# A change to a kernel

A Trainium2 kernel in Tile for eight cores. Each change is traced through the code before it is run; then its result is given, and at the end why.

## The inputs

From the reference program:

~~~python
kernel_name = 'mk_seq_preln_d1_jaxref_r4_333e51'
~~~

The reference program's inputs, by name, type and shape, before any split over the cores:

~~~text
L0_attn_u: bfloat16 [8, 1024, 256]
L0_attn_W_in: bfloat16 [2088, 256]
L0_attn_conv_w: bfloat16 [544, 1, 4]
L0_attn_conv_b: bfloat16 [544]
L0_attn_dt_bias: bfloat16 [8]
L0_attn_A_log: bfloat16 [8]
L0_attn_D_param: bfloat16 [8]
L0_attn_ln_gamma: bfloat16 [512]
L0_attn_ln_beta: bfloat16 [512]
L0_attn_W_gate: bfloat16 [512, 512]
L0_attn_b_gate: bfloat16 [512]
L0_attn_W_out: bfloat16 [256, 1024]
L0_ffn_W_fc: bfloat16 [1024, 256]
L0_ffn_ln_w: bfloat16 [1024]
L0_ffn_ln_b: bfloat16 [1024]
L0_ffn_W_proj: bfloat16 [256, 1024]
~~~

## The kernel

This version passes the check below.

~~~python
import contextlib
import concourse.bass as bass
from concourse import mybir
from concourse.kernels.custom_comms.operand import get_peer_info
from concourse.libnrt import ArmIdentity
BF = mybir.dt.bfloat16
F32 = mybir.dt.float32
ALU = mybir.AluOpType
AF = mybir.ActivationFunctionType
P = 128
T = 1024
NT = 8
D = 256
DI = 512
H = 8
N = 16
HID = 1024
PIECES = (2, 2, 1, 1, 1, 1)
def input_shard_spec():
    return {"L0_attn_u": (("core_a", "core_b", "hbm"), None, None)}
def kernel(tc, ins, outs):
    nc = tc.nc
    V, S, G, PE, SP = nc.vector, nc.scalar, nc.gpsimd, nc.tensor, nc.sync
    MM = PE.matmul
    u = ins["L0_attn_u"]
    W_in = ins["L0_attn_W_in"]
    conv_w = ins["L0_attn_conv_w"]
    conv_b = ins["L0_attn_conv_b"]
    out = outs[0]
    X = mybir.AxisListType.X
    with contextlib.ExitStack() as es:
        per = es.enter_context(tc.sbuf_pool(name="per", bufs=1))
        wk = es.enter_context(tc.sbuf_pool(name="wk", bufs=2))
        psm = es.enter_context(tc.psum_pool(name="psm", bufs=1))
        early = contextlib.ExitStack()
        pa = early.enter_context(tc.sbuf_pool(name="pa", bufs=1))
        wk3 = early.enter_context(tc.sbuf_pool(name="wk3", bufs=3))
        BANKS = {"g": 2, "x": 2, "y": 2, "s": 1, "t": 1}
        def bank(shape, dt, tag):
            return psm.tile(shape, dt, name=tag, bufs=BANKS[tag])
        def pt(name, shape, dt=BF):
            return per.tile(shape, dt, name=name)
        def pe_(name, shape, dt=BF):
            return pa.tile(shape, dt, name=name)
        def row(ap1d):
            return ap1d.unsqueeze(0).broadcast_to((P, ap1d.shape[0]))
        S.preload_act_table_set("natural_log_exp_and_others")
        U = pt("U", [P, NT, D])
        for q in range(4):
            SP.dma_start(out=U[:, q * 2:(q + 1) * 2, :], in_=u[0, q * 256:(q + 1) * 256, :].rearrange("(i p) d -> p i d", p=P))
        WbT = pe_("WbT", [P, 2, 48])
        SP.dma_start_transpose(out=WbT[:], in_=W_in[2040:2088, :])
        WxT = pe_("WxT", [P, 2, DI])
        SP.dma_start_transpose(out=WxT[:], in_=W_in[1536:2048, :])
        brow = pe_("brow", [P, 40])
        V.memset(brow[:].bitcast(F32), 0.0)
        S.dma_start(out=brow[0:1, 32:40], in_=ins["L0_attn_dt_bias"][:].unsqueeze(0))
        S.dma_start(out=brow[0:1, 0:32], in_=conv_b[DI:DI + 32].unsqueeze(0))
        cwbc = pe_("cwbc", [P, 32, 4])
        S.dma_start(out=cwbc[:].rearrange("p c k -> p (c k)"), in_=row(conv_w[DI:DI + 32, 0, :].rearrange("c k -> (c k)")))
        alog = pt("alog", [P, H])
        S.dma_start(out=alog[:], in_=row(ins["L0_attn_A_log"][:]))
        cw = pe_("cw", [P, 4, 4])
        S.dma_start(out=cw[:], in_=conv_w[0:DI, 0, :].rearrange("(b p) k -> p b k", p=P))
        cb = pe_("cb", [P, 4])
        S.dma_start(out=cb[:], in_=conv_b[0:DI].rearrange("(b p) -> p b", p=P))
        dpar = pt("dpar", [P, H])
        S.dma_start(out=dpar[:], in_=row(ins["L0_attn_D_param"][:]))
        WzT = pe_("WzT", [P, 2, 1024])
        SP.dma_start_transpose(out=WzT[:, :, DI:2 * DI], in_=W_in[DI:2 * DI, :])
        SP.dma_start_transpose(out=WzT[:, :, 0:DI], in_=W_in[0:DI, :])
        vr = pt("vr", [P, P])
        V.memset(vr[:].bitcast(F32), 0.0)
        r0 = 0
        for nm, n in (("L0_attn_ln_gamma", 4), ("L0_attn_ln_beta", 4), ("L0_attn_b_gate", 4), ("L0_ffn_ln_w", 8), ("L0_ffn_ln_b", 8)):
            SP.dma_start(out=vr[r0:r0 + n, :], in_=ins[nm][:].rearrange("(b p) -> b p", p=P))
            r0 += n
        WfT = pt("WfT", [P, 2, HID])
        SP.dma_start_transpose(out=WfT[:], in_=ins["L0_ffn_W_fc"][:, :])
        WpT = pt("WpT", [P, 8, D])
        SP.dma_start_transpose(out=WpT[:], in_=ins["L0_ffn_W_proj"][:, :])
        WgT = pt("WgT", [P, 4, DI])
        SP.dma_start_transpose(out=WgT[:], in_=ins["L0_attn_W_gate"][:, :])
        WoT = pt("WoT", [P, 8, D])
        SP.dma_start_transpose(out=WoT[:], in_=ins["L0_attn_W_out"][:, :])
        onesb = pt("onesb", [P, P])
        G.memset(onesb[:], 1.0)
        warm = bank([P, 4, P], F32, "g")
        for _ in range(20):
            MM(warm[:], onesb[:], onesb[:].unsqueeze(1).broadcast_to((P, 4, P)), start=True, stop=True)
        def keep_warm(n, tag):
            wt = bank([P, 4, P], F32, tag)
            for _ in range(n):
                MM(wt[:], onesb[:], onesb[:].unsqueeze(1).broadcast_to((P, 4, P)), start=True, stop=True)
        ident = pt("ident", [P, P])
        G.affine_select(ident[:], onesb[:], pattern=[[-1, P]], compare_op=ALU.is_equal, fill=0.0, base=0, channel_multiplier=1)
        epsb = pt("epsb", [P, 1], F32)
        G.memset(epsb[:], 1e-5)
        mhalf = pt("mhalf", [P, 4], F32)
        G.memset(mhalf[:], -0.5)
        zt = pt("zt", [P, 8])
        G.memset(zt[:].bitcast(F32), 0.0)
        onesf = pt("onesf", [P, P], F32)
        G.memset(onesf[:], 1.0)
        T80 = pe_("T80", [P, NT, 80])
        G.memset(T80[:].rearrange("p a b -> p (a b)").bitcast(F32), 0.0)
        tri = pe_("tri", [P, P], F32)
        G.affine_select(tri[:], onesf[:], pattern=[[1, P]], compare_op=ALU.is_ge, fill=0.0, base=0, channel_multiplier=-1)
        W4 = pe_("W4", [P, 2, 4, 32])
        hmask = pt("hmask", [P, H], F32)
        G.affine_select(hmask[:], onesf[:, 0:H], pattern=[[-N, H]], compare_op=ALU.is_ge, fill=0.0, base=0, channel_multiplier=1)
        G.affine_select(hmask[:], hmask[:], pattern=[[N, H]], compare_op=ALU.is_ge, fill=0.0, base=N - 1, channel_multiplier=-1)
        sel = []
        for nm, bases in (("selv", (0, 8)), ("selc", (64, 72))):
            parts = []
            for j, b0 in enumerate(bases):
                t = pt(f"{nm}{j}", [P, H], F32)
                G.affine_select(t[:], onesf[:, 0:H], pattern=[[-1, H]], compare_op=ALU.is_equal, fill=0.0, base=-b0, channel_multiplier=1)
                parts.append(t)
            G.tensor_tensor(parts[0][:], parts[0][:], parts[1][:], op=ALU.add)
            sel.append(parts[0])
        selv, selc = sel
        lsel = pt("lsel", [P, 2], F32)
        G.affine_select(lsel[:, 0:1], onesf[:, 0:1], pattern=[[0, 1]], compare_op=ALU.is_ge, fill=0.0, base=-64, channel_multiplier=1)
        G.affine_select(lsel[:, 1:2], onesf[:, 0:1], pattern=[[0, 1]], compare_op=ALU.is_ge, fill=0.0, base=15, channel_multiplier=-1)
        BC80 = pe_("BC80", [P, 2, NT, 64])
        G.memset(BC80[:].rearrange("p a b c -> p (a b c)").bitcast(F32), 0.0)
        bmask = pe_("bmask", [P, H, 64])
        G.tensor_copy(bmask[:], hmask[:].unsqueeze(2).broadcast_to((P, H, 64)))
        dI = pe_("dI", [P, H, P])
        G.tensor_tensor(dI[:], ident[:].unsqueeze(1).broadcast_to((P, H, P)), dpar[:].unsqueeze(2).broadcast_to((P, H, P)), op=ALU.mult)
        xnT = pe_("xnT", [P, 2, 3 + T])
        mv1 = pt("mv1", [P, NT, 2], F32)
        lv1 = pt("lv1", [P, NT], F32)
        rs1 = pt("rs1", [P, NT], F32)
        nm1 = pt("nm1", [P, 4], F32)
        xpT = pe_("xpT", [P, 4, 3 + T])
        mlpT = pt("mlpT", [P, 4, T])
        x0T = mlpT
        cwf = pe_("cwf", [P, 4, 4], F32)
        cbf = pe_("cbf", [P, 4], F32)
        diag = pe_("diag", [P, 4, 4, P])
        c3 = lambda name, dt=F32: per.tile([P, NT, H], dt, name=name)
        def mkdiag(lo_, hi_):
            for j in range(lo_, hi_):
                (G if j >= 8 else V).tensor_scalar(diag[:, j // 4, j % 4, :], ident[:], cwf[:, j // 4, j % 4:j % 4 + 1], None, op0=ALU.mult)
        def proj(wcol, Wt, hf, tag):
            pp = bank([P, 512], F32, tag)
            for dk in range(2):
                MM(pp[:], Wt[:, dk, wcol:wcol + P], xnT[:, dk, 3 + hf * 512:3 + (hf + 1) * 512], start=(dk == 0), stop=(dk == 1))
            return pp
        def xevac(b, hf, pp):
            dst = xpT[:, b, 3 + hf * 512:3 + (hf + 1) * 512]
            if b >= 1:
                V.tensor_copy(dst, pp[:])
                return
            with tc.issue_after(lins.ins):
                S.copy(dst, pp[:])
        man = contextlib.ExitStack()
        man.enter_context(tc.manual_schedule(engines={mybir.EngineType.DVE, mybir.EngineType.Activation}))
        V.memset(xnT[:, :, 0:3], 0.0)
        V.memset(xpT[:, :, 0:3], 0.0)
        aneg = per.tile([P, H], F32, name="aneg")
        xns = []
        def stats(i):
            st = wk.tile([P, 6], F32, name="bnst", bufs=4)
            V.bn_stats(st[:], U[:, i, :])
            return st
        def lnexp(sl_):
            S.activation(lv1[:, sl_], mv1[:, sl_, 1], AF.Ln, bias=epsb[:])
            S.activation(rs1[:, sl_], lv1[:, sl_], AF.Exp, scale=-0.5)
        def norm_act(i):
            xn = wk.tile([P, D], BF, name="xn", bufs=6)
            S.activation(xn[:], U[:, i, :], AF.Identity, scale=rs1[:, i:i + 1], bias=nm1[:, i:i + 1])
            return xn
        def norm_dve(i):
            xn = wk.tile([P, D], BF, name="xn", bufs=6)
            V.tensor_scalar(xn[:], U[:, i, :], mv1[:, i, 0:1], rs1[:, i:i + 1], op0=ALU.subtract, op1=ALU.mult)
            return xn
        sts = []
        for i in range(NT):
            sts.append(stats(i))
            if i in (1, 2, 3):
                V.bn_aggr(mv1[:, i - 1, :], sts[i - 1][:])
            if i == 3:
                V.bn_aggr(mv1[:, 3, :], sts[3][:])
                lnexp(slice(0, 4))
            if i in (5, 6):
                V.bn_aggr(mv1[:, i - 1, :], sts[i - 1][:])
            if i == 5:
                V.scalar_tensor_tensor(nm1[:], mv1[:, 0:4, 0], -1.0, rs1[:, 0:4], op0=ALU.mult, op1=ALU.mult)
                xns = [norm_act(0), norm_act(1)]
        V.bn_aggr(mv1[:, 6, :], sts[6][:])
        V.bn_aggr(mv1[:, 7, :], sts[7][:])
        lnexp(slice(4, 8))
        xns += [norm_act(2), norm_dve(3)]
        def xpose(tp, ii, xn):
            for dk in range(2):
                PE.transpose(tp[:, dk, ii * P:(ii + 1) * P], xn[:, dk * P:(dk + 1) * P], ident[:])
        tps = [bank([P, 2, 512], BF, "x") for _ in range(2)]
        for ii in range(4):
            xpose(tps[0], ii, xns[ii])
        V.tensor_copy(cwf[:], cw[:])
        V.tensor_copy(cbf[:], cb[:])
        mkdiag(8, 16)
        for ii in range(4):
            xpose(tps[1], ii, norm_dve(4 + ii))
        keep_warm(3, "y")
        S.copy(xnT[:, :, 3:515], tps[0][:])
        for dk in range(2):
            V.tensor_tensor(W4[:, dk, :, :], WbT[:, dk, 8:40].unsqueeze(1).broadcast_to((P, 4, 32)),
                            cwbc[:].rearrange("p c k -> p k c"), op=ALU.mult)
        V.tensor_copy(xnT[:, :, 515:1027], tps[1][:])
        mkdiag(0, 4)
        dtp = bank([P, NT, H], F32, "s")
        for i in range(NT):
            MM(dtp[:, i, :], onesb[:], brow[:, 32:40], start=True, stop=False)
            for dk in range(2):
                MM(dtp[:, i, :], xnT[:, dk, i * P + 3:i * P + 3 + P], WbT[:, dk, 40:48], start=False, stop=(dk == 1))
        S.activation(aneg[:], alog[:], AF.Exp)
        dtx = dtp[:]
        ab = c3("ab")
        S.activation(ab[:], dtx, AF.Abs)
        mkdiag(4, 8)
        ee = c3("ee")
        S.activation(ee[:], ab[:], AF.Exp, scale=-1.0)
        sl = c3("sl")
        S.activation(sl[:], ee[:], AF.Ln, bias=1.0)
        dt = c3("dt")
        V.scalar_tensor_tensor(dt[:], dtx, 0.0, sl[:], op0=ALU.max, op1=ALU.add)
        a = c3("a")
        V.scalar_tensor_tensor(a[:], dt[:], -1.0, aneg[:].unsqueeze(1).broadcast_to((P, NT, H)), op0=ALU.mult, op1=ALU.mult)
        dtc = c3("dtc")
        V.tensor_scalar(dtc[:], dt[:], 1e-19, None, op0=ALU.max)
        lnd = c3("lnd")
        S.activation(lnd[:], dtc[:], AF.Ln)
        cump = bank([P, 2, NT * H], F32, "y")
        MM(cump[:, 0, :], tri[:], a[:].rearrange("p c h -> p (c h)"), start=True, stop=True)
        MM(cump[:, 1, :], onesf[:], a[:].rearrange("p c h -> p (c h)"), start=True, stop=True)
        cum = cump[:, 0, :].rearrange("p (c h) -> p c h", h=H)
        tot = cump[:, 1, :].rearrange("p (c h) -> p c h", h=H)
        wv = c3("wv")
        V.tensor_tensor(wv[:], lnd[:], cum, op=ALU.subtract)
        V.tensor_copy(T80[:, :, 0:8], cum)
        V.tensor_copy(T80[:, :, 64:72], wv[:])
        V.tensor_tensor(T80[:, :, 8:16], cum, T80[:, :, 0:8], op=ALU.subtract)
        V.tensor_tensor(T80[:, :, 72:80], wv[:], T80[:, :, 64:72], op=ALU.subtract)
        hlp = bank([80, T], BF, "t")
        for c in range(NT):
            PE.transpose(hlp[:, c * P:(c + 1) * P], T80[:, c, :], ident[:])
        keep_warm(7, "x")
        we = c3("we")
        V.tensor_tensor(we[:], wv[:], tot, op=ALU.add)
        tsel = c3("tsel")
        V.tensor_tensor(tsel[:], tot, hmask[:].unsqueeze(1).broadcast_to((P, NT, H)), op=ALU.mult)
        ecum = c3("ecum", BF)
        S.activation(ecum[:], cum, AF.Exp)
        dsum = pt("dsum", [P, NT], F32)
        V.tensor_reduce(dsum[:], tsel[:], op=ALU.add, axis=X)
        HL = pe_("HL", [80, T])
        L = pe_("L", [80, T])
        V.tensor_copy(HL[:, 0:512], hlp[:, 0:512])
        lins = S.activation(L[:, 0:512], HL[:, 0:512], AF.Identity, scale=lsel[0:80, 0:1], bias=lsel[0:80, 1:2])
        man.close()
        R = pe_("R", [P, H, T])
        E = pe_("E", [P, NT, H, P])
        def mkR(h, hf):
            ts = slice(hf * 512, (hf + 1) * 512)
            (G if hf and h < 5 else V).tensor_scalar(R[0:80, h, ts], HL[:, ts], selv[0:80, h:h + 1], selc[0:80, h:h + 1], op0=ALU.mult, op1=ALU.add)
        eins = []
        def epj(c, j):
            ep = bank([P, 512], F32, "yyx"[(c + j) % 3])
            MM(ep[:], L[:, c * P:(c + 1) * P], R[0:80, j * 4:(j + 1) * 4, c * P:(c + 1) * P], start=True, stop=True)
            eins.append(S.activation(E[:, c, j * 4:(j + 1) * 4, :].rearrange("p h t -> p (h t)"), ep[:], AF.Exp))
            Ej = E[:, c, j * 4:(j + 1) * 4]
            G.affine_select(Ej, Ej, pattern=[[0, 4], [1, P]], compare_op=ALU.is_ge, fill=0.0, base=0, channel_multiplier=-1)
        def x0proj(b):
            for hf in range(2):
                pp = proj(DI + b * P, WzT, hf, "g")
                (S.copy if b else V.tensor_copy)(x0T[:, b, hf * 512:(hf + 1) * 512], pp[:])
        for h in range(4):
            mkR(h, 0)
        V.tensor_copy(HL[:, 512:], hlp[:, 512:])
        G.tensor_scalar(L[:, 512:], HL[:, 512:], lsel[0:80, 0:1], lsel[0:80, 1:2], op0=ALU.mult, op1=ALU.add)
        bcp = bank([P, NT, 32], F32, "s")
        for i in range(NT):
            MM(bcp[:, i, :], onesb[:], brow[:, 0:32], start=True, stop=False)
            for k in range(4):
                for dk in range(2):
                    MM(bcp[:, i, :], xnT[:, dk, i * P + k:i * P + k + P], W4[:, dk, k, :], start=False, stop=(k == 3 and dk == 1))
        xproj = lambda b, hf: xevac(b, hf, proj(b * P, WxT, hf, "g"))
        for hf in range(2):
            xproj(0, hf)
        for c in range(4):
            epj(c, 0)
        for h in range(4, 8):
            mkR(h, 0)
        bcs = pe_("bcs", [P, NT, 32], F32)
        sg = pe_("sg", [P, NT, 32], F32)
        bins = V.tensor_copy(bcs[:], bcp[:])
        S.activation(sg[:], bcs[:], AF.Exp, scale=-1.0)
        S.activation(sg[:], sg[:], AF.Ln, bias=1.0)
        S.activation(sg[:], sg[:], AF.Exp, scale=-1.0)
        wend = c3("wend", BF)
        S.activation(wend[:], we[:], AF.Exp)
        BC = pe_("BC", [P, NT, 32])
        V.tensor_tensor(BC[:], bcs[:], sg[:], op=ALU.mult)
        for j in range(2):
            V.tensor_copy(BC80[:, j, :, 0:N], BC[:, :, j * N:(j + 1) * N])
        dec = pt("dec", [P, NT], F32)
        S.activation(dec[:], dsum[:], AF.Exp)
        for hf in range(2):
            xproj(1, hf)
        for c in range(4):
            epj(c, 1)
        for h in range(4):
            mkR(h, 1)
        for hf in range(2):
            xproj(2, hf)
        for c in range(4, 8):
            epj(c, 0)
        for h in range(4, 8):
            mkR(h, 1)
        for hf in range(2):
            xproj(3, hf)
        Bw = pe_("Bw", [P, NT, H, N])
        Cw = pe_("Cw", [P, NT, H, N])
        for dst, o, wgt in ((Cw, N, ecum), (Bw, 0, wend)):
            G.tensor_tensor(dst[:], BC[:, :, o:o + N].unsqueeze(2).broadcast_to((P, NT, H, N)), wgt[:].unsqueeze(3).broadcast_to((P, NT, H, N)), op=ALU.mult)
        bT = pe_("bT", [P, 2, 4, P])
        CwT = pe_("CwT", [P, T])
        CB = pe_("CB", [P, NT, P])
        def mulM(c):
            V.tensor_tensor(E[:, c], E[:, c], CB[:, c, :].unsqueeze(1).broadcast_to((P, H, P)), op=ALU.mult)
        for j in range(2):
            SP.dma_start_transpose(out=bT[:, j], in_=BC80[:, j].rearrange("p c n -> p (c n)"))
        for c in range(4, 8):
            epj(c, 1)
        x0proj(0)
        for par in range(2):
            cbp = bank([P, 4, P], F32, "st"[par])
            rows = slice(par * 64, par * 64 + N)
            for g in range(4):
                MM(cbp[:, g, :], bT[rows, 0, g, :], bT[rows, 1, g, :], start=True, stop=True)
            V.tensor_copy(CB[:].rearrange("p (g two) t -> p two g t", two=2)[:, par], cbp[:])
        thr = pt("thr", [P, 4], F32)
        Wq = pt("Wq", [P, 8, D])
        lo = pe_("lo", [P, 1024])
        bsum = pt("bsum", [P, D], F32)
        wsm = pt("wsm", [P, D], F32)
        asum = pt("asum", [P, 4], F32)
        def absum(w, j):
            with tc.issue_after(sins[-1].ins):
                flat = (WfT, WpT)[w][:].rearrange("p a b -> p (a b)")
                S.activation(lo[:], flat[:, j * 1024:(j + 1) * 1024], AF.Abs, accum_out=asum[:, 2 * w + j:2 * w + j + 1])
        def quant_thr():
            gp = bank([P, 2], F32, "t")
            av = asum[:].rearrange("p (w j) -> p w j", j=2)
            for j in range(2):
                MM(gp[:], onesf[:], av[:, :, j], start=(j == 0), stop=(j == 1))
            V.tensor_scalar(thr[:, 0:2], gp[:], 1.0 / (HID * D), 1e-6, op0=ALU.mult, op1=ALU.add)
            V.tensor_scalar(thr[:, 0:2], thr[:, 0:2], 0.5, None, op0=ALU.mult)
            V.tensor_scalar(thr[:, 2:4], thr[:, 0:2], -1.0, None, op0=ALU.mult)
        def quant_w(w, js=(0, 1)):
            flat = (WfT, WpT)[w][:].rearrange("p a b -> p (a b)")
            for j in js:
                part = flat[:, j * 1024:(j + 1) * 1024]
                V.tensor_scalar(lo[:], part, thr[:, 2 + w:3 + w], None, op0=ALU.is_lt)
                V.tensor_scalar(part, part, thr[:, w:w + 1], None, op0=ALU.is_gt)
                V.tensor_tensor(part, part, lo[:], op=ALU.subtract)
        def quant_sums():
            for hb in range(8):
                V.tensor_scalar(Wq[:, hb, :], WpT[:, hb, :], vecf[:, 12 + hb:13 + hb], None, op0=ALU.mult)
        gb = T80[:, :, 0:34]
        hl34 = HL[0:34, 0:D]
        sel2 = pe_("sel2", [34, 2])
        rsel = HL[0:34, D:2 * D].rearrange("p (a b) -> p a b", a=2)
        def quant_consts():
            G.memset(T80[:].rearrange("p a b -> p (a b)").bitcast(F32), 0.0)
            for o in (0, 32):
                V.tensor_copy(gb[:, :, o:o + 2], vecf[:, 12:28].rearrange("p (a b) -> p b a", a=2))
            G.tensor_tensor(sel2[:, 0:2], ident[0:34, 0:2], ident[0:34, 32:34], op=ALU.add)
            G.tensor_copy(rsel, sel2[:].unsqueeze(2).broadcast_to((34, 2, P)))
        def quant_sums2():
            rp_ = bank([34, D], F32, "g")
            for hb in range(8):
                MM(rp_[:], gb[:, hb, :], WpT[:, hb, :], start=(hb == 0), stop=(hb == 7))
            V.tensor_copy(hl34, rp_[:])
            V.tensor_tensor(hl34[32:34, :], rp_[32:34, :], hl34[32:34, :], op=ALU.subtract)
        def quant_sums3():
            sp2 = bank([P, 2, D], F32, "g")
            for j in range(2):
                MM(sp2[:, j, :], rsel[:, j, :], hl34, start=True, stop=True)
            S.copy(wsm[:], sp2[:, 0, :])
            S.copy(bsum[:], sp2[:, 1, :])
        xs = pe_("xs", [P, NT, DI])
        ynT = pt("ynT", [P, 4, T])
        mvy = pt("mvy", [P, NT, 2], F32)
        rsy = pt("rsy", [P, NT, 3], F32)
        nmy = pt("nmy", [P, NT], F32)
        Ssts = [pe_(f"Sst{j}", [P, DI], F32) for j in range(2)]
        Sbds = [None] * NT
        sins = []
        xsT = R[:, 0:4, :]
        def conv(b, hf):
            ts = slice(hf * 512, (hf + 1) * 512)
            xp = bank([P, 512], F32, "x")
            for k in range(4):
                MM(xp[:], diag[:, b, k, :], xpT[:, b, hf * 512 + k:hf * 512 + k + 512], start=(k == 0), stop=(k == 3))
            with tc.issue_after(eins[-1].ins):
                sins.append(S.activation(xsT[:, b, ts], xp[:], AF.Silu, bias=cbf[:, b:b + 1]))
            SP.dma_start_transpose(out=xs[:, hf * 4:hf * 4 + 4, b * P:(b + 1) * P], in_=xsT[:, b, ts])
        def state(c):
            sp = bank([P, DI], F32, "s")
            MM(sp[:], Bw[:, c].rearrange("p h n -> p (h n)"), xs[:, c, :], start=True, stop=True)
            Sst = Ssts[c % 2]
            if c == 0:
                V.tensor_copy(Sst[:], sp[:])
            else:
                V.scalar_tensor_tensor(Sst[:], Ssts[1 - c % 2][:], dec[:, c:c + 1], sp[:], op0=ALU.mult, op1=ALU.add)
            Sbds[c] = wk3.tile([P, H, 64], BF, name="Sbd", bufs=6)
            G.tensor_tensor(Sbds[c][:], Sst[:].rearrange("p (h q) -> p h q", h=H), bmask[:], op=ALU.mult)
        def zproj(b, hf):
            pz = bank([P, 512], F32, "g")
            for dk in range(2):
                MM(pz[:], WzT[:, dk, b * P:(b + 1) * P], xnT[:, dk, 3 + hf * 512:3 + (hf + 1) * 512], start=(dk == 0), stop=(dk == 1))
            zs = wk3.tile([P, 512], BF, name="zs")
            sins.append(S.activation(zs[:], pz[:], AF.Silu))
            V.tensor_tensor(mlpT[:, b, hf * 512:(hf + 1) * 512], x0T[:, b, hf * 512:(hf + 1) * 512], zs[:], op=ALU.mult)
        def yout(c):
            yp = bank([P, DI], F32, "yyyyyyxy"[c])
            if c > 0:
                MM(yp[:], CwT[:, c * P:(c + 1) * P], Sbds[c - 1][:].rearrange("p h q -> p (h q)"), start=True, stop=False)
            for h in range(H):
                sl_ = slice(h * 64, (h + 1) * 64)
                MM(yp[:, sl_], E[:, c, h, :], xs[:, c, sl_], start=(c == 0), stop=False)
                MM(yp[:, sl_], dI[:, h, :], xs[:, c, sl_], start=False, stop=(c == 0 or h == H - 1))
            st = wk.tile([P, 6], F32, name="bnst", bufs=4)
            V.bn_stats(st[:], yp[:])
            V.bn_aggr(mvy[:, c, :], st[:])
            V.tensor_scalar(rsy[:, c, 0:1], mvy[:, c, 1:2], 1e-5, None, op0=ALU.add)
            G.tensor_tensor(rsy[:, c, 1:2], rsy[:, c, 0:1], mhalf[:, 0:1], op=ALU.pow)
            V.tensor_scalar(nmy[:, c:c + 1], mvy[:, c, 0:1], -1.0, None, op0=ALU.mult)
            bias = G.tensor_tensor(rsy[:, c, 2:3], nmy[:, c:c + 1], rsy[:, c, 1:2], op=ALU.mult)
            if c == NT - 1:
                with tc.issue_after(bias.ins):
                    G.memset(every[0][:, 0, 0, 0:1], 0.0)
            yn = wk.tile([P, DI], BF, name="yn")
            S.activation(yn[:], yp[:], AF.Identity, scale=rsy[:, c, 1:2], bias=rsy[:, c, 2:3])
            if c < 6:
                SP.dma_start_transpose(out=ynT[:, :, c * P:(c + 1) * P], in_=yn[:])
                return
            tp = bank([P, 4, P], BF, "t")
            for b in range(4):
                PE.transpose(tp[:, b, :], yn[:, b * P:(b + 1) * P], ident[:])
            S.copy(ynT[:, :, c * P:(c + 1) * P], tp[:])
        y2 = [pt(f"y2{hf}", [P, 4, 512]) for hf in range(2)]
        def affine(hf):
            ts = slice(hf * 512, (hf + 1) * 512)
            for b in range(4):
                V.tensor_scalar(ynT[:, b, ts], ynT[:, b, ts], vecf[:, b:b + 1], vecf[:, 4 + b:5 + b], op0=ALU.mult, op1=ALU.add)
        def gate(hf, ob):
            ts = slice(hf * 512, (hf + 1) * 512)
            gp = bank([P, 512], F32, "g")
            for kb in range(4):
                MM(gp[:], WgT[:, kb, ob * P:(ob + 1) * P], ynT[:, kb, ts], start=(kb == 0), stop=(kb == 3))
            th = wk.tile([P, 512], BF, name="th")
            S.activation(th[:], gp[:], AF.Tanh, bias=hbg[:, ob:ob + 1], scale=0.5)
            V.scalar_tensor_tensor(y2[hf][:, ob, :], th[:], 1.0, ynT[:, ob, ts], op0=ALU.add, op1=ALU.mult)
        conv(0, 0)
        mulM(0)
        mulM(1)
        conv(1, 0)
        mulM(2)
        SP.dma_start_transpose(out=CwT[:].rearrange("p (c t) -> p c t", c=NT), in_=Cw[:].rearrange("p c h n -> p (c h n)"))
        mulM(3)
        conv(2, 0)
        mulM(4)
        conv(3, 0)
        x0proj(1)
        mulM(5)
        zproj(0, 0)
        absum(0, 0)
        x0proj(2)
        mulM(6)
        conv(0, 1)
        state(0)
        zproj(0, 1)
        x0proj(3)
        conv(1, 1)
        absum(0, 1)
        mulM(7)
        state(1)
        vp = bank([P, P], BF, "s")
        PE.transpose(vp[:], vr[:], ident[:])
        vecf = pt("vecf", [P, 28], F32)
        vins = V.tensor_copy(vecf[:], vp[:, 0:28])
        hbg = pt("hbg", [P, 4], F32)
        V.tensor_scalar(hbg[:], vecf[:, 8:12], 0.5, None, op0=ALU.mult)
        X1 = pt("X1", [P, NT, D], F32)
        every = [pt(f"every{q}", [P, 7, n, D]) for q, n in enumerate(PIECES)]
        xn2T = pt("xn2T", [P, 2, T])
        mv2 = pt("mv2", [P, NT, 2], F32)
        rs2 = pt("rs2", [P, NT, 4], F32)
        def out_pre(g):
            op = bank([P, 2, D], F32, "sxyy"[g])
            MM(op[:], ident[:], U[:, 2 * g:2 * g + 2, :], start=True, stop=False)
            for j in range(2):
                i = 2 * g + j
                for kb in range(4):
                    MM(op[:, j, :], mlpT[:, kb, i * P:(i + 1) * P], WoT[:, kb, :], start=False, stop=False)
            return op
        def out_suf(g, op):
            gs = slice(2 * g, 2 * g + 2)
            for j in range(2):
                ii = (2 * g + j) % 4
                for kb in range(4):
                    MM(op[:, j, :], y2[g // 2][:, kb, ii * P:(ii + 1) * P], WoT[:, 4 + kb, :], start=False, stop=(j == 1 and kb == 3))
            sts = []
            for j in range(2):
                st = wk.tile([P, 6], F32, name="bnst", bufs=4)
                V.bn_stats(st[:], op[:, j, :])
                sts.append(st)
            for j in range(2):
                V.bn_aggr(mv2[:, 2 * g + j, :], sts[j][:])
            pw = V.tensor_scalar(rs2[:, gs, 0], mv2[:, gs, 1], 1e-5, None, op0=ALU.add)
            G.tensor_tensor(rs2[:, gs, 1], rs2[:, gs, 0], mhalf[:, 0:2], op=ALU.pow)
            if True:
                k = 2 * g + 1
                with tc.issue_after(pw.ins):
                    pw = V.tensor_scalar(rs2[:, k, 2:3], mv2[:, k, 0:1], -1.0, None, op0=ALU.mult)
                G.tensor_tensor(rs2[:, k, 3:4], rs2[:, k, 1:2], rs2[:, k, 2:3], op=ALU.mult)
            return pw
        def out_norm(g, op):
            xns = []
            for j in range(2):
                i = 2 * g + j
                xn = wk.tile([P, D], BF, name="xn", bufs=6)
                if j == 1:
                    S.activation(xn[:], op[:, j, :], AF.Identity, scale=rs2[:, i, 1:2], bias=rs2[:, i, 3:4])
                else:
                    V.tensor_scalar(xn[:], op[:, j, :], mv2[:, i, 0:1], rs2[:, i, 1:2], op0=ALU.subtract, op1=ALU.mult)
                xns.append(xn)
            return xns
        def out_res(g, op):
            V.tensor_tensor(X1[:, 2 * g:2 * g + 2, :], op[:], bsum[:].unsqueeze(1).broadcast_to((P, 2, D)), op=ALU.add)
        def outp2(g):
            op = out_pre(g)
            pw = out_suf(g, op)
            with tc.issue_after(pw.ins):
                out_res(g, op)
            return out_norm(g, op)
        def tpose(tp, g, xns):
            for ii, xn in enumerate(xns):
                for dk in range(2):
                    PE.transpose(tp[:, dk, ii * P:(ii + 1) * P], xn[:, dk * P:(dk + 1) * P], ident[:])
            n = len(xns) * P
            S.copy(xn2T[:, :, g * 256:g * 256 + n], tp[:, :, 0:n])
        zn = [(b, hf) for b in range(1, 4) for hf in range(2)]
        for c in range(6):
            d = c + 2
            if c < 2:
                conv(d, 1)
            zproj(*zn[c])
            yout(c)
            if d < NT - 1:
                state(d)
            if c < 2:
                absum(1, c)
            if c == 1:
                quant_thr()
            elif c == 2:
                quant_w(1, (0,))
            elif c == 3:
                quant_consts()
            elif c == 4:
                quant_w(1, (1,))
        with tc.issue_after(sins[-1].ins):
            S.preload_act_table_set("gelu_and_others")
        yout(6)
        yout(7)
        affine(0)
        quant_w(0, (0,))
        for ob in range(4):
            gate(0, ob)
        with tc.issue_after(vins.ins):
            V.tensor_scalar(WoT[:, 4:8, :].rearrange("p a b -> p (a b)"), WoT[:, 4:8, :].rearrange("p a b -> p (a b)"), 0.5, None, op0=ALU.mult)
        affine(1)
        quant_sums2()
        quant_sums3()
        xa = outp2(0)
        xa += outp2(1)
        quant_w(0, (1,))
        for ob in range(4):
            gate(1, ob)
        tpose(bank([P, 2, 512], BF, "t"), 0, xa[0:2])
        tpose(bank([P, 2, 512], BF, "s"), 1, xa[2:4])
        early.close()
        pl = es.enter_context(tc.sbuf_pool(name="pl", bufs=1, reuse_waits="tile"))
        hTs = [pl.tile([P, 8, 512], BF, name=f"hT{hf}") for hf in range(2)]
        hT2s = [pl.tile([P, 8, 512], BF, name=f"hTq{hf}") for hf in range(2)]
        mine = [pl.tile([P, n, D], BF, name=f"mine{q}") for q, n in enumerate(PIECES)]
        fl = lambda t: t[:].rearrange("p r i d -> p r (i d)")
        m2s = [pt(f"m2{g}", [P, 5, 4], F32) for g in range(3)]
        GROUPS = ((0, 4), (4, 6), (6, 8))
        SB = "sts"
        last = []
        def fc(g, hooks={}):
            t0, t1 = GROUPS[g]
            n = (t1 - t0) * P
            hf, o = t0 // 4, (t0 % 4) * P
            per_bank = 512 // n
            hT, hT2 = hTs[hf], hT2s[hf]
            sp = bank([P, t1 - t0, 2], F32, SB[g])
            MM(sp[:].rearrange("p a b -> p (a b)"), onesb[:], zt[:, 0:2 * (t1 - t0)], start=True, stop=False)
            steps = [list(range(h, h + per_bank)) for h in range(0, 8, per_bank)]
            def stat(k):
                for hb in steps[k]:
                    for ii in range(t1 - t0):
                        for j, src in enumerate((hT, hT2)):
                            MM(sp[:, ii, j:j + 1], src[:, hb, o + ii * P:o + (ii + 1) * P], onesb[:, 0:1], start=False, stop=(hb == 7 and ii == t1 - t0 - 1 and j == 1))
            for k, hbs in enumerate(steps):
                fp = bank([P, per_bank, n], F32, "xxt"[k % 3] if g == 0 else "x")
                for jj, hb in enumerate(hbs):
                    for dk in range(2):
                        MM(fp[:, jj, :], WfT[:, dk, hb * P:(hb + 1) * P], xn2T[:, dk, t0 * P:t1 * P], start=(dk == 0), stop=(dk == 1))
                hs = slice(hbs[0], hbs[-1] + 1)
                S.activation(hT[:, hs, o:o + n], fp[:], AF.Gelu)
                (G if k == 0 and g == 0 else V).tensor_tensor(hT2[:, hs, o:o + n], hT[:, hs, o:o + n], hT[:, hs, o:o + n], op=ALU.mult)
                if k >= 2:
                    stat(k - 2)
                if k in hooks:
                    hooks[k]()
            def flush():
                stat(len(steps) - 2)
                stat(len(steps) - 1)
                return chain if g else chain()
            def chain():
                m2 = m2s[g]
                N_ = slice(0, t1 - t0)
                if True:
                    V.tensor_scalar(m2[:, 0, N_], sp[:, :, 0], -1.0 / HID, None, op0=ALU.mult)
                V.tensor_tensor(m2[:, 1, N_], m2[:, 0, N_], m2[:, 0, N_], op=ALU.mult)
                V.scalar_tensor_tensor(m2[:, 2, N_], sp[:, :, 1], 1.0 / HID, m2[:, 1, N_], op0=ALU.mult, op1=ALU.subtract)
                last[:] = [V.tensor_scalar(m2[:, 2, N_], m2[:, 2, N_], 0.0, 1e-5, op0=ALU.max, op1=ALU.add)]
                if g == 0:
                    for N2 in (slice(0, 2), slice(2, 4)):
                        G.tensor_tensor(m2[:, 3, N2], m2[:, 2, N2], mhalf[:, N2], op=ALU.pow)
                else:
                    G.tensor_tensor(m2[:, 3, N_], m2[:, 2, N_], mhalf[:, N_], op=ALU.pow)
                    G.tensor_tensor(m2[:, 4, N_], m2[:, 0, N_], m2[:, 3, N_], op=ALU.mult)
            return flush
        FT = "ggyyggyy"
        def fmain(i):
            hf, ii = divmod(i, 4)
            pp = bank([P, D], F32, FT[i])
            for hb in range(8):
                MM(pp[:], hTs[hf][:, hb, ii * P:(ii + 1) * P], Wq[:, hb, :], start=(hb == 0), stop=(hb == 7))
            return pp
        def m2of(i):
            g = 0 if i < 4 else i // 2 - 1
            return m2s[g], i - GROUPS[g][0]
        def centre(i, pp):
            m2, k = m2of(i)
            pm = pl.tile([P, D], F32, name=f"pm{i}")
            V.scalar_tensor_tensor(pm[:], wsm[:], m2[:, 0, k:k + 1], pp[:], op0=ALU.mult, op1=ALU.add)
            return pm
        def zfix(i):
            m2, k = m2of(i)
            V.scalar_tensor_tensor(X1[:, i, :], wsm[:], m2[:, 4, k:k + 1], X1[:, i, :], op0=ALU.mult, op1=ALU.add)
        def fin(i, pp):
            m2, k = m2of(i)
            q = next(q for q in range(len(PIECES)) if sum(PIECES[:q + 1]) > i)
            V.scalar_tensor_tensor(mine[q][:, i - sum(PIECES[:q]), :], pp[:], m2[:, 3, k:k + 1], X1[:, i, :], op0=ALU.mult, op1=ALU.add)
        def fproj(q):
            for i in range(sum(PIECES[:q]), sum(PIECES[:q + 1])):
                fin(i, centre(i, fmain(i)))
        by_logical = {a.logical: a for a in (ArmIdentity(k, n=128) for k in range(128))}
        def peer_of(arm):
            return get_peer_info(arm.pa, by_logical[arm.logical - arm.logical % 8].pa)
        with tc.collective(replica_groups=[list(range(8))], shared_outs=[fl(e) for e in every], sems=len(PIECES)) as cc:
            def send(q):
                for arm in tc.SwitchCoreId([mybir.EngineType.Pool], n=128):
                    r = arm.logical % 8
                    n = bin(peer_of(arm).peer_dma_mask).count("1") if r else 0
                    if r:
                        to = peer_of(arm)
                        cc.remote_dma(fl(every[q])[:, r - 1, :], mine[q][:].rearrange("p i d -> p (i d)"), remote_sem=cc.sems[q],
                                      pid=to.peer_pid, routing_id=to.peer_routing_id, dma_engine_mask=to.peer_dma_mask)
                    else:
                        if q == 0:
                            cc.wait_entry_barrier(synchronizes=[fl(every[0])])
                        got = sum(bin(peer_of(by_logical[arm.logical + k]).peer_dma_mask).count("1") for k in range(1, 8))
                        cc.wait_inc(cc.sems[q], got, acquire=[fl(every[q])])
            xb, xc = [], []
            quant_sums()
            f0 = fc(0, {3: lambda: xb.extend(outp2(2)), 5: lambda: xc.extend(outp2(3))})
            f0()
            tp = bank([P, 2, 512], BF, "t")
            tpose(tp, 2, xb)
            fproj(0)
            send(0)
            tpose(tp, 3, xc)
            fproj(1)
            send(1)
            f1 = fc(1)
            with tc.manual_schedule(engines={mybir.EngineType.DVE}):
                pm = {}
                def early4():
                    f1()()
                    pm[4] = centre(4, fmain(4))
                def send4():
                    fin(4, pm[4])
                    send(2)
                f2 = fc(2, {1: early4, 2: send4})
                chain2 = f2()
                zfix(5)
                fin(5, fmain(5))
                send(3)
                chain2()
                fin(6, centre(6, fmain(6)))
                send(4)
                zfix(7)
                fin(7, fmain(7))
                send(5)
            pid = SP.partition_id()
            with tc.If(pid == 0):
                for q, n in enumerate(PIECES):
                    for j in range(n):
                        i = sum(PIECES[:q]) + j
                        SP.dma_start(out=out[0, i * P:(i + 1) * P, :], in_=mine[q][:, j, :])
                        SP.dma_start(out=out[1:8, i * P:(i + 1) * P, :].rearrange("r p d -> p r d"), in_=every[q][:, :, j, :])
~~~

## The check

Each version is built for the chip and then run in the instruction-level simulator with its race detector on. The run must end, and the outputs must be finite and agree with the reference within bounds. A version can fail by a data race, a semaphore race, a deadlock, NaN or inf, wrong values, a read of memory that it has not written, or a refusal by the build. The simulator fills memory that was never written with NaN and refuses most reads of bytes that still belong to an earlier tile. Tile gives a tile its slot at its first write; tiles of one tag take their slots in the order in which the code first writes them, while other ready work may be reordered; a deadlock over slots is found when the kernel is built.

## Change 1, to the kernel above

~~~diff
--- before.py
+++ after.py
@@ -62,10 +62,10 @@
         S.dma_start(out=alog[:], in_=row(ins["L0_attn_A_log"][:]))
         cw = pe_("cw", [P, 4, 4])
         S.dma_start(out=cw[:], in_=conv_w[0:DI, 0, :].rearrange("(b p) k -> p b k", p=P))
+        dpar = pt("dpar", [P, H])
+        S.dma_start(out=dpar[:], in_=row(ins["L0_attn_D_param"][:]))
         cb = pe_("cb", [P, 4])
         S.dma_start(out=cb[:], in_=conv_b[0:DI].rearrange("(b p) -> p b", p=P))
-        dpar = pt("dpar", [P, H])
-        S.dma_start(out=dpar[:], in_=row(ins["L0_attn_D_param"][:]))
         WzT = pe_("WzT", [P, 2, 1024])
         SP.dma_start_transpose(out=WzT[:, :, DI:2 * DI], in_=W_in[DI:2 * DI, :])
         SP.dma_start_transpose(out=WzT[:, :, 0:DI], in_=W_in[0:DI, :])
@@ -201,7 +201,6 @@
         for ii in range(4):
             xpose(tps[0], ii, xns[ii])
         V.tensor_copy(cwf[:], cw[:])
-        V.tensor_copy(cbf[:], cb[:])
         mkdiag(8, 16)
         for ii in range(4):
             xpose(tps[1], ii, norm_dve(4 + ii))
@@ -280,6 +279,7 @@
                 (S.copy if b else V.tensor_copy)(x0T[:, b, hf * 512:(hf + 1) * 512], pp[:])
         for h in range(4):
             mkR(h, 0)
+        G.tensor_copy(cbf[:], cb[:])
         V.tensor_copy(HL[:, 512:], hlp[:, 512:])
         G.tensor_scalar(L[:, 512:], HL[:, 512:], lsel[0:80, 0:1], lsel[0:80, 1:2], op0=ALU.mult, op1=ALU.add)
         bcp = bank([P, NT, 32], F32, "s")
@@ -473,24 +473,16 @@
         conv(1, 0)
         mulM(2)
         SP.dma_start_transpose(out=CwT[:].rearrange("p (c t) -> p c t", c=NT), in_=Cw[:].rearrange("p c h n -> p (c h n)"))
+        conv(2, 0)
         mulM(3)
-        conv(2, 0)
-        mulM(4)
         conv(3, 0)
         x0proj(1)
+        mulM(4)
         mulM(5)
-        zproj(0, 0)
+        x0proj(2)
         absum(0, 0)
-        x0proj(2)
         mulM(6)
-        conv(0, 1)
-        state(0)
-        zproj(0, 1)
-        x0proj(3)
-        conv(1, 1)
-        absum(0, 1)
         mulM(7)
-        state(1)
         vp = bank([P, P], BF, "s")
         PE.transpose(vp[:], vr[:], ident[:])
         vecf = pt("vecf", [P, 28], F32)
@@ -556,15 +548,22 @@
                     PE.transpose(tp[:, dk, ii * P:(ii + 1) * P], xn[:, dk * P:(dk + 1) * P], ident[:])
             n = len(xns) * P
             S.copy(xn2T[:, :, g * 256:g * 256 + n], tp[:, :, 0:n])
-        zn = [(b, hf) for b in range(1, 4) for hf in range(2)]
+        state(0)
+        FILL = (
+            ((conv, 0, 1), (zproj, 0, 0)),
+            ((conv, 1, 1), (x0proj, 3)),
+            ((conv, 2, 1), (zproj, 1, 0), (zproj, 2, 0)),
+            ((conv, 3, 1), (zproj, 3, 0), (zproj, 0, 1)),
+            ((zproj, 1, 1), (zproj, 2, 1)),
+            ((zproj, 3, 1),),
+        )
         for c in range(6):
-            d = c + 2
-            if c < 2:
-                conv(d, 1)
-            zproj(*zn[c])
             yout(c)
-            if d < NT - 1:
-                state(d)
+            state(c + 1)
+            for f, *args in FILL[c]:
+                f(*args)
+            if c == 0:
+                absum(0, 1)
             if c < 2:
                 absum(1, c)
             if c == 1:
~~~

### Trace

1. Hunks in order.
 - Hunk 1: the `dpar` tile and its DMA on the `S` queue move ahead of `cb`; pools `per` and `pa` keep the same tiles and sizes.
 - Hunk 2: `V.tensor_copy(cbf[:], cb[:])` leaves the manual DVE section.
 - Hunk 3: `G.tensor_copy(cbf[:], cb[:])` appears after the first four `mkR` calls.
 - Hunk 4: the `mulM`, `x0proj`, `conv` and `zproj` calls are reordered. `conv(0,1)`, `conv(1,1)`, `state(0)`, `state(1)`, `x0proj(3)`, `zproj(0,*)` and `absum(0,1)` leave this place. Tags "x", "g" and "s" are touched.
 - Hunk 5: `zn` goes, `FILL` arrives, and the loop becomes `yout(c)`, `state(c + 1)`, then the fills. It touches `xs`, `xsT`, `mlpT`, `Ssts`, `Sbds`, tags "s", "x", "g", "y", and `lo`/`asum`.

2. Hunk 1. Does anything read `dpar` or `cb` before its DMA is written in the code? `dI` reads `dpar` much later, and `cbf` is the only reader of `cb`. Both DMAs still precede those lines, and Tile generates the waits, so the swap only changes issue order.

3. Hunks 2 and 3. Is the GpSimd copy legal, and is it before the first reader? `cb` is BF `[P, 4]` and `cbf` is F32 `[P, 4]`, both SBUF; the Trainium skill's bar on GpSimd concerns PSUM operands, and none is here. The first reader is `bias=cbf[:, b:b + 1]` in `conv`, whose first call `conv(0, 0)` comes far below. On the Pool queue its neighbours are `mkdiag` and `affine_select` work and the `L[:, 512:]` scalar op; none touches `cbf`. The removed vector line had no reader inside the manual section. The write precedes every read.

4. Hunk 4, `mulM`. All eight, 0 to 7, are still called once: 0, 1, 2, 3, 4, 5, 6, 7. Each multiplies `E[:, c]` by `CB[:, c]`, and all come before the first `yout`. Nothing is lost.

5. `x0T = mlpT`, so `x0proj(b)` must precede `zproj(b, hf)` or the product would be overwritten. `x0proj(0)` is in the passing part, and 1 and 2 stand in hunk 4. `x0proj(3)` is in `FILL[1]`. The `zproj` calls are (0,0) at c=0; (1,0), (2,0) at c=2; (3,0), (0,1) at c=3; (1,1), (2,1) at c=4; (3,1) at c=5. That is eight distinct pairs, and (3,0) at c=3 follows `x0proj(3)` at c=1. The set is complete and ordered for `out_pre`.

6. `absum`. Is `sins` non-empty at `absum(0, 0)`? `conv(3, 0)` has appended to it, so `sins[-1]` exists. The columns of `asum` are (0,0) in hunk 4, (0,1) and (1,0) at c=0, and (1,1) at c=1; `quant_thr()` at c=1 follows the last one. The `lo` tile is rewritten by each in sequence, with vector use only from c=2. All four columns are written before the threshold matmul reads them.

7. `preload_act_table_set("gelu_and_others")` is hung after `sins[-1]`. The last append is now from `zproj(3, 1)` in `FILL[5]`, which is again the final `Silu` in the code. The role is unchanged.

8. Slots. Tag "s" has one bank: after `cbp` come `vp`, then the `sp` of `state(0)`, `state(1)` and so on to 6, then `out_pre(0)`. `vp` is read only by `vecf`; each `sp` only by `Sst`. A holder waits for nothing that is first written later in the same tag. Tag "x" is used by the four `conv(b,1)` and then by `yout(6)`, each drained by its own `Silu` or norm. The `Sbd` tag has six buffers: `state(6)` at c=5 takes the slot of `Sbds[0]`, whose reader `yout(1)` ran at c=1. No cycle over slots appears.

9. The state recurrence. `state(0)` before the loop, then `state(c + 1)` gives 1 to 6 at c=0 to 5. `yout(c)` reads `Sbds[c - 1]`: `yout(1)` needs `state(0)`, `yout(5)` needs `state(4)` from c=3, `yout(7)` needs `state(6)` from c=5. `Ssts[c % 2]` alternates as before. The index chain holds.

10. The data that `state` reads: `MM(sp[:], Bw[:, c]..., xs[:, c, :], ...)` takes all 512 columns of chunk c. Who writes them? `conv(b, hf)` issues `xs[:, hf * 4:hf * 4 + 4, b * P:(b + 1) * P]`. Chunks 0 to 3 come from `conv(0..3, 0)`, all in hunk 4 or above it. So `state(0)` through `state(3)` and `yout(0)` through `yout(3)` read written bytes.

11. Chunks 4 to 7 need `conv(0..3, 1)`. By hand:
 - c=0: `yout(0)`, `state(1)`, then `conv(0, 1)` writes columns 0:128.
 - c=1: `yout(1)`, `state(2)`, then `conv(1, 1)` writes 128:256.
 - c=2: `yout(2)`, `state(3)`, then `conv(2, 1)` writes 256:384.
 - c=3: `yout(3)`, `state(4)`, and only then `FILL[3]` runs `conv(3, 1)`, writing 384:512.
 Thus `state(4)` reads `xs[:, 4, 384:512]` before any line has written it.

12. Could the scheduler move the transposing DMA ahead of that matmul? Tile tracks dependencies from the order in the code; the read stands first, so the later DMA is a write after a read and must wait for it. Every schedule therefore has the read first, and it is not a race. In the passing code `conv(3, 1)` stood at c=1 and `state(4)` at c=2.

13. What lies in those bytes? `xs` is a tile of `pa` with `bufs=1`, and `pa` is opened at the start with `per`, `wk` and `wk3`; nothing earlier printed occupied that space. The bytes were never written, so the simulator holds NaN there. The matmul contracts over all partitions, so `sp[:, 384:512]` becomes NaN. `Sst` of state 4 takes it, `dec` carries it into states 5 and 6, and `Sbds[4]` multiplies it by `bmask`, where zero does not cancel NaN. `yout(5)` then spreads it through `bn_stats` to its whole rows.

14. `yout(4)` at c=4 reads `xs[:, 4]` after `conv(3, 1)`, and `yout(5)` to `yout(7)` likewise; the early read is confined to `state(4)`.

15. Weighing. The build finds nothing in space, operands or slots. The one certain fault is `state(4)` reading the last quarter of `xs` chunk 4 ahead of `conv(3, 1)`. The unwritten read is the first event; NaN downstream is its consequence and the nearest alternative label. The forecast is failure by a read of memory never written.

Verdict before the run: it reads memory that it has not written, or goes out of bounds (chance of passing: 3 in 100).

### Result

The version read memory that it had not written, or went out of bounds.

~~~text
concourse.bass_interp.WorkerFailure: Worker process crashed during simulation: 1 (exit code 1), 2 (exit code 1), 3 (exit code 1), 4 (exit code 1), 5 (exit code 1), 6 (exit code 1), 7 (exit code 1), 8 (exit code 1)
Worker 1 raised RuntimeError: Attempt to read data for sbuf tensor xs_633 (id: 99) accessed memory that's partially uninitialized
(The other workers' errors are in this exception's `raised`, and on stderr.)
~~~

## Trying a fix

Step 11 found this fault: the message's partially uninitialized `xs_633` is `xs`, whose chunk 4 lacks columns 384:512 when `state(4)` reads it ahead of `conv(3, 1)`. The repair moves `conv(3, 1)` into `FILL[2]`, the last fill before that read.

~~~diff
--- before.py
+++ after.py
@@ -553,6 +553,6 @@
             ((conv, 0, 1), (zproj, 0, 0)),
             ((conv, 1, 1), (x0proj, 3)),
-            ((conv, 2, 1), (zproj, 1, 0), (zproj, 2, 0)),
-            ((conv, 3, 1), (zproj, 3, 0), (zproj, 0, 1)),
+            ((conv, 2, 1), (conv, 3, 1), (zproj, 1, 0), (zproj, 2, 0)),
+            ((zproj, 3, 0), (zproj, 0, 1)),
             ((zproj, 1, 1), (zproj, 2, 1)),
             ((zproj, 3, 1),),
~~~

All four second-half `conv` calls now precede `state(4)` at c=3, so chunks 4 to 7 of `xs` are written before any read. The counts of `conv` and `zproj` calls stay the same. Tag "x" serves two convolutions in a row with two banks, each drained by its `Silu`, so no slot cycle follows. The remaining risk is a second fault in the reordered loop that the first one hid; the order of `x0proj`, `absum` and `quant_thr` shows none. Chance of passing: 90 in 100.

The patched version passed the check.

The pass confirms that, with `conv(3, 1)` in `FILL[2]`, the reordered loop reads only written bytes and no second fault shows; nothing was run on a chip. The patch cures the fault and adds no order beyond the missing one. It gives up only the place of one `conv` in the spread, so trip 2 now holds two. By the order of the code, placing `state(c + 1)` after the first entry of each unpatched `FILL[c]` would also mend it.

## Why change 1 failed

The rule that decides the case is that Tile takes dependencies from the order of the code: a read that stands first stays ahead of the later DMA write, so no wait can supply the missing bytes. Before the change, `conv(d, 1)` put `conv(3, 1)` at c=1 and `state(d)` put `state(4)` at c=2.

A chip would be harmed (not run): the matmul would multiply whatever SBUF held there, and `dec` would carry the wrong state into states 5 and 6, so that `yout(5)` to `yout(7)` would read wrong states.

The trace in hindsight. The forecast before the change was right. Steps 11 and 12 decided it, and both hold. Recounted: eight distinct `zproj` pairs, four `absum` calls before `quant_thr()`, `state(0)` to `state(6)` each once, and `state(6)` reusing the slot of `Sbds[0]`. The result confirms the unwritten read as first event. The NaN spread of step 13 was not seen, since the simulator stopped at the read. The pass of the patched version settles for the simulator the doubts over slots, the `cbf` copy and the `x0proj` order, though no hunk was run alone.

To carry over. When a loop's calls are regrouped into a table of fill work, list for each trip which slices every call writes, and check that a reader of a whole row, such as `xs[:, c, :]`, comes after the last of its slice writers.
